# Conditioned attention, feed-forward and graph attention over sixteen batch pairs

A Trainium2 kernel in raw Bass, and a series of changes to it. Each change is traced through the code, then its result is given.

The kernel works on 32 batch items as 16 pairs, in an attention phase, a feed-forward phase and a graph-attention phase. Each engine runs its own program, made of unrolled first bodies, a `Fori` loop and unrolled last bodies, with work for later pairs started early. TensorE writes projections, scores and transposes into PSUM; ScalarE does the exponentials and many PSUM copies; VectorE does maxima, normalisation and residuals; GpSimd does elementwise work and part of the loads and stores. Order between engines comes from counting semaphores such as `proj_full`/`proj_saved`, `turn_full`/`turn_saved` and `misc_full`/`misc_saved`, whose expected values are computed from the pair and the task or unit number. Matmuls and transposes complete in program order (the Trainium skill, "TensorE: Matmul & The Clock Gate"), so one increment on the last of a group covers everything TensorE issued before it.

## The inputs

The reference program's inputs, by name, type and shape:

~~~text
x: float32 [32, 128, 128]
cond_1024: float32 [32, 128]
mask_BxSxSx11_ik0: int32 [32, 128, 128, 11]
L0_cond_W_mod: float32 [128, 768]
L0_cond_b_mod: float32 [768]
L0_cond_W_qkv: float32 [128, 3072]
L0_cond_W_out: float32 [1024, 128]
L0_cond_b_out: float32 [128]
L0_cond_W1: float32 [128, 512]
L0_cond_b1: float32 [512]
L0_cond_W2: float32 [512, 128]
L0_cond_b2: float32 [128]
L1_cond_W_self: float32 [128, 256]
L1_cond_b_self: float32 [128]
L1_cond_w_bias: float32 [11]
L1_cond_b_bias: float32 []
L1_cond_Wq: float32 [2, 128, 128]
L1_cond_bq: float32 [2, 128]
L1_cond_Wk: float32 [2, 128, 128]
L1_cond_bk: float32 [2, 128]
L1_cond_Wout: float32 [2, 16, 8, 128]
L1_cond_bout: float32 [2, 128]
~~~

## The kernel

This version passes the check below. Parts that the changes do not touch are left out, as marked.

~~~python
import numpy as np
import concourse.bass as bass
from concourse import mybir
from contextlib import ExitStack
B, T, D = 32, 128, 128
PAIRS = B // 2
HEADS, DH = 16, 64
INNER = HEADS * DH
CHUNKS = INNER // 128
MLP = 512
MCH = MLP // 128
EPS = 1e-5
QSCALE = DH ** -0.5
NG = 20
L = 11
GH, GD = 16, 8
GSCALE = float(GD) ** -0.5
NEG = -9000000000000000.0
ROWS = 3
COLS = 6
F32 = mybir.dt.float32
F32R = mybir.dt.float32r
I32 = mybir.dt.int32
ALU = mybir.AluOpType
ACT = mybir.ActivationFunctionType
AX = mybir.AxisListType
# ... lines 27 to 35 left out
def zero_wait(eng, s, value):
    if not isinstance(value, int) or value > 0:
        eng.wait_ge(s, value)
KEPT = 11
def setup_phase(nc, g, a, ctx):
    def sb(name, shape, dt=F32):
        return ctx.enter_context(nc.sbuf_tensor(name, shape, dt))
    def sem(name):
        return ctx.enter_context(nc.semaphore(name))
# ... lines 45 to 57 left out
    SPLIT = 512
    PARTS = 3 * INNER // SPLIT
    ORDER = (0, 2, 1, 3, 4, 5)
# ... lines 61 to 75 left out
    COL_OF = (0, 1, 3, 4, 5)
    ROW_OF = 2
# ... lines 78 to 157 left out
    def tensor(pe):
        pe.wait_ge(silu_steps, 3)
        pe.wait_ge(wmod_loaded, 16)
        for n, j in enumerate(COL_OF):
            last = pe.matmul(col_ps[:, n, :], w_mod[:, j, :], siluT[:], start=True, stop=True)
        last.then_inc(cols_ready, 1)
        pe.matmul(row_ps[:, 0, :], siluT[:], w_mod[:, ROW_OF, :], start=True, stop=True)
        pe.wait_ge(wself_loaded, 16)
        pe.matmul(row_ps[:, 1, :], cT[:], g.w_self[:, 1, :], start=True, stop=True).then_inc(rows_ready, 1)
        pe.wait_ge(ident_steps, 2)
# ... lines 168 to 170 left out
def attention_phase(nc, g, ctx, setup, ffn, graph):
    def sb(name, shape, dt=F32):
        return ctx.enter_context(nc.sbuf_tensor(name, shape, dt))
    def sem(name):
        return ctx.enter_context(nc.semaphore(name))
# ... lines 176 to 223 left out
    TASKS = 14
# ... lines 225 to 235 left out
    def wait_saved(eng, i, k):
        eng.wait_ge(proj_saved[k % 2], task_count(i, k))
    def wait_bank(eng, i, k):
        zero_wait(eng, proj_saved[k % 2], task_count(i, k) - 1)
    def more(i, k):
        return not isinstance(i, int) or 0 <= i + k < PAIRS
    def run_bodies(eng, body):
        body(0)
        with eng.Fori(1, PAIRS - 2) as i:
            body(i)
        body(PAIRS - 2)
        body(PAIRS - 1)
    def sync(sp):
        setup.sync(sp)
    def gpsimd(pool):
# ... lines 251 to 264 left out
        def body(i):
            if more(i, 2):
                pool.wait_ge(xhat_ready, i * 2 + 4)
                load_x(i + 2)
            if more(i, -1):
                pool.wait_ge(x1_ready, i)
                pool.dma_start(g.x1_p[i - 1], x1[:]).then_inc(x1_stored, 16)
                load_residual(i)
                pool.wait_ge(x1_stored, i * 16)
                add_bias(i)
            if more(i, 2):
                rstd_of(i + 2)
# ... lines 277 to 291 left out
        pool.wait_ge(x1_ready, PAIRS)
        pool.dma_start(g.x1_p[PAIRS - 1], x1[:]).then_inc(x1_stored, 16)
    def tensor(pe):
        def turn_x(i):
# ... lines 296 to 310 left out
        def project_v(i, k, half, b):
# ... lines 312 to 317 left out
            pe.matmul(dst, xT_lo[:, toks], g.wq_hi[:, cols], start=False,
                      stop=True).then_inc(proj_full[k % 2], 1)
        def scores(i, unit, qk_body, qk_tasks):
            par, half, b = unit % 2, unit // 2 % 2, unit % 2
            for k in qk_tasks[2:]:
                wait_saved(pe, qk_body, k)
            zero_wait(pe, exp_done, i * 32 + (unit - 1) * 8)
            for j in range(4):
                for e in range(2):
# ... lines 327 to 330 left out
            last.then_inc(scores_ready, 1)
        def turn_p(i, unit, grp):
            par = unit % 2
            pe.wait_ge(p_ready, i * 8 + (2 * unit + grp + 1))
            pe.wait_ge(turn_saved[grp], i * 8 + (2 * unit + 1) if grp == 0 else i * 4 + (unit + 1))
            for m in range(4):
                last = pe.transpose(t_ps[grp][:, m * T:m * T + T], p[:, par, 4 * grp + m, :], g.ident[:])
            last.then_inc(turn_full[grp], 1)
        def probs_v(i, unit):
            half, b = unit // 2, unit % 2
            if half:
                wait_saved(pe, i, V1[b])
            else:
                wait_saved(pe, i - 1, V0[b])
            pe.wait_ge(turn_saved[0], i * 8 + (2 * unit + 2))
            pe.wait_ge(turn_saved[1], i * 4 + (unit + 2))
            for j in range(4):
                for e in range(2):
                    head = 8 * half + 2 * j + e
                    last = pe.matmul(t_ps[0][64 * e:64 * e + 64, j * T:j * T + T],
                                     v[:, b, head * DH:head * DH + DH], pT[:, 2 * j + e, :],
                                     start=True, stop=True)
            last.then_inc(turn_full[0], 1)
        def project_out(i):
            wait_bank(pe, i, OUT)
            pe.wait_ge(turn_saved[0], i * 8 + 1)
            for b in range(2):
                for c in range(CHUNKS):
# ... lines 359 to 361 left out
        def body(i):
            nxt = more(i, 1)
            scores(i, 2, i - 1, QK1)
            turn_p(i, 0, 0)
            turn_p(i, 0, 1)
            project_v(i, V1[0], 1, 0)
            project_v(i, V1[1], 1, 1)
            if nxt:
                turn_x(i)
            probs_v(i, 0)
            if more(i, -1):
                project_out(i)
            scores(i, 3, i - 1, QK1)
            turn_p(i, 1, 0)
            if nxt:
                pe.wait_ge(xT_split, i * 2 + 4)
                project_qk(i, QK0[0])
            turn_p(i, 1, 1)
            if nxt:
                for k in QK0[1:]:
                    project_qk(i, k)
            probs_v(i, 1)
            if nxt:
                project_qk(i, QK1[0])
                scores(i, 4, i, QK0)
            turn_p(i, 2, 0)
            turn_p(i, 2, 1)
            if nxt:
                project_qk(i, QK1[1])
                project_v(i, V0[0], 0, 0)
            probs_v(i, 2)
            if nxt:
                scores(i, 5, i, QK0)
            turn_p(i, 3, 0)
            if nxt:
                project_qk(i, QK1[2])
            turn_p(i, 3, 1)
            if nxt:
                project_qk(i, QK1[3])
                project_v(i, V0[1], 0, 1)
            probs_v(i, 3)
# ... lines 403 to 423 left out
    def scalar(act):
        def save(i, k, dst):
            act.wait_ge(proj_full[k % 2], task_count(i, k))
            act.activation(dst, proj_ps[k % 2], ACT.Copy).then_inc(proj_saved[k % 2], 1)
        def save_qk(i, k):
            c = (QK0 + QK1).index(k)
            save(i, k, qk[:, c].rearrange("p w b t -> p (w b t)"))
        def save_v(i, k, half, b):
            save(i, k, v[:, b, half * 512:half * 512 + 512])
        def save_turned(i, unit):
            act.wait_ge(turn_full[1], i * 4 + (unit + 1))
            act.activation(pT[:, 4:8, :].rearrange("p m t -> p (m t)"), t_ps[1], ACT.Copy).then_inc(turn_saved[1], 1)
        def exps(i, unit, first, count):
            par = unit % 2
            if first == 0:
                act.wait_ge(max_ready, i * 4 + (unit + 1))
            for m in range(first, first + count):
                j, e = m // 2, m % 2
                act.activation(p[:, par, m, :], s_ps[par][:, e, j, :], ACT.Exp,
                               bias=neg_max[:, par, 4 * e + j:4 * e + j + 1],
                               accum_out=p_sum[:, par, m:m + 1]).then_inc(exp_done, 1)
        def body(i):
            nxt = more(i, 1)
            save_turned(i, 0)
            save_v(i, V1[0], 1, 0)
            save_v(i, V1[1], 1, 1)
            exps(i, 2, 0, 8)
            if nxt:
                save_qk(i, QK0[0])
            save_turned(i, 1)
            if nxt:
                save_qk(i, QK0[1])
            exps(i, 3, 0, 2)
            if nxt:
                save_qk(i, QK0[2])
            exps(i, 3, 2, 2)
            if nxt:
                save_qk(i, QK0[3])
            exps(i, 3, 4, 4)
            if nxt:
                save_qk(i, QK1[0])
            save_turned(i, 2)
            if nxt:
                save_qk(i, QK1[1])
                exps(i, 4, 0, 4)
                save_v(i, V0[0], 0, 0)
                exps(i, 4, 4, 4)
                save_qk(i, QK1[2])
            save_turned(i, 3)
            if nxt:
                exps(i, 5, 0, 2)
                save_qk(i, QK1[3])
                exps(i, 5, 2, 6)
                save_v(i, V0[1], 0, 1)
        setup.scalar(act)
        for k in QK0 + QK1[:2]:
            save_qk(-1, k)
        exps(0, 0, 0, 8)
        save_v(-1, V0[0], 0, 0)
# ... lines 483 to 487 left out
    def vector(dve):
        def ln_moments(i):
            dve.wait_ge(x_loaded, i * 16 + 16)
            for b in range(2):
                dve.bn_stats(stats[:, b, :], x_in[:, b, :]).then_inc(ln_stats_made, 1)
        def ln_aggregate():
            for b in range(2):
                dve.bn_aggr(meanvar[:, b, :], stats[:, b, :]).then_inc(ln_stats_made, 1)
# ... lines 496 to 500 left out
        def modulate(i):
            dve.tensor_copy(shsc[:], g.modT[:, bass.ds(i * 2 + 2, 2), 0:2]
                            if not isinstance(i, int) else g.modT[:, 2 * i + 2:2 * i + 4, 0:2]
                            ).then_inc(shsc_ready, 1)
            dve.wait_ge(shsc_ready, i + 2)
            dve.wait_ge(proj_full[0], task_count(i, XT))
            for b in range(2):
                last = dve.tensor_scalar(xT[:, b, :], proj_ps[0][:, b * T:b * T + T], shsc[:, b, 1:2],
                                         shsc[:, b, 0:1], ALU.mult, ALU.add)
            last.then_inc(proj_saved[0], 1)
            flat = xT[:].rearrange("p b t -> p (b t)")
            wait_saved(dve, i, XT)
            dve.tensor_copy(xT_hi[:], flat).then_inc(xT_split, 1)
            dve.wait_ge(xT_split, i * 2 + 3)
            dve.tensor_tensor(xT_lo[:], flat, xT_hi[:].bitcast(F32), ALU.subtract).then_inc(xT_split, 1)
        def row_max(i, unit):
            par = unit % 2
            dve.wait_ge(scores_ready, i * 4 + (unit + 1))
            dve.tensor_reduce(out=neg_max[:, par, :].rearrange("p (e j) -> p e j", e=2), in_=s_ps[par],
                              op=ALU.max, axis=AX.X, negate=True).then_inc(max_ready, 1)
        def normalise(i, unit, grp):
            par = unit % 2
            if grp == 0:
                dve.wait_ge(exp_done, i * 32 + (8 * unit + 8))
                dve.reciprocal(p_rsum[:, par, :], p_sum[:, par, :]).then_inc(rsum_ready, 1)
                dve.wait_ge(rsum_ready, i * 4 + (unit + 1))
            for m in range(4 * grp, 4 * grp + 4):
                last = dve.tensor_scalar(p[:, par, m, :], p[:, par, m, :], p_rsum[:, par, m:m + 1],
                                         None, ALU.mult)
            last.then_inc(p_ready, 1)
        def save_turned(i, unit):
            dve.wait_ge(turn_full[0], i * 8 + (2 * unit + 1))
            dve.tensor_copy(pT[:, 0:4, :].rearrange("p m t -> p (m t)"), t_ps[0]).then_inc(turn_saved[0], 1)
        def save_oT(i, unit):
            half, b = unit // 2, unit % 2
            dve.wait_ge(turn_full[0], i * 8 + (2 * unit + 2))
            dve.tensor_copy(oT[:, b, 4 * half:4 * half + 4, :].rearrange("p c t -> p (c t)"),
                            t_ps[0]).then_inc(turn_saved[0], 1)
        def residual(i):
            flat = lambda t: t[:].rearrange("p b f -> p (b f)")
            dve.wait_ge(x_gb_ready, i)
            dve.wait_ge(proj_full[1], task_count(i, OUT))
            dve.tensor_tensor(flat(gated), proj_ps[1][:, 0:2 * D], flat(gate),
                              ALU.mult).then_inc(proj_saved[1], 1)
            wait_saved(dve, i, OUT)
            dve.tensor_tensor(flat(x1), flat(gated), flat(x_gb), ALU.add).then_inc(x1_ready, 1)
        def body(i):
            nxt, second_next = more(i, 1), more(i, 2)
            row_max(i, 2)
            save_turned(i, 0)
            normalise(i, 1, 0)
            if nxt:
                modulate(i)
            normalise(i, 1, 1)
            if more(i, -1):
                residual(i)
            save_oT(i, 0)
            row_max(i, 3)
            save_turned(i, 1)
            normalise(i, 2, 0)
            normalise(i, 2, 1)
            save_oT(i, 1)
            if second_next:
                ln_moments(i + 2)
            if nxt:
                row_max(i, 4)
            if second_next:
                dve.wait_ge(ln_stats_made, i * 4 + 10)
            save_turned(i, 2)
            if second_next:
                ln_aggregate()
            normalise(i, 3, 0)
            normalise(i, 3, 1)
            save_oT(i, 2)
            if nxt:
                row_max(i, 5)
            save_turned(i, 3)
            if nxt:
                normalise(i, 4, 0)
                normalise(i, 4, 1)
            if second_next:
                ln_apply(i + 2)
            save_oT(i, 3)
        for n in range(2):
            dve.memset(neg_max[:], 0.0).then_inc(turn_saved[n], 1)
            dve.wait_ge(turn_saved[n], 1)
        part = setup.parts
        part["make_silu"](dve)
# ... lines 589 to 614 left out
def step_from(s, k):
    return Step(s.half + (s.par + k) // 2, (s.par + k) % 2)
def more(s, k):
    return not isinstance(s.n, int) or 0 <= s.n + k < PAIRS
def ffn_phase(nc, g, ctx, graph):
    def sb(name, shape, dt=F32):
        return ctx.enter_context(nc.sbuf_tensor(name, shape, dt))
    def sem(name):
        return ctx.enter_context(nc.semaphore(name))
# ... lines 624 to 663 left out
    x2_ready = sem("f_x2_ready")
    def run_bodies(eng, body, start_graph):
        for n in range(-1, 4):
            body(Step(n // 2, n % 2))
        with eng.Fori(2, PAIRS // 2 - 2) as r:
            body(Step(r, 0))
            body(Step(r, 1))
        for n in range(PAIRS - 4, PAIRS + 2):
            if n == PAIRS and start_graph:
                start_graph(eng)
            body(Step(n // 2, n % 2))
    def sync(sp):
        def load_x(s):
            sp.dma_start(x_in[:, s.par], g.x1_p[s.n]).then_inc(x_loaded[s.par], 16)
        def body(s):
            if more(s, 4):
                sp.wait_ge(xhat_ready, step_from(s, 2).n * 2 + 2)
                load_x(step_from(s, 4))
        sp.wait_ge(g.x1_stored, 2 * 16)
        load_x(Step(0, 0))
        load_x(Step(0, 1))
        sp.wait_ge(g.x1_stored, PAIRS * 16)
        body(Step(-1, 0))
        run_bodies(sp, body, None)
    def gpsimd(pool, first=False):
        def load_res(s):
            pool.dma_start(x_res[:, s.par], g.x1_p[s.n]).then_inc(res_loaded[s.par], 16)
        def rstd_of(s):
            pool.wait_ge(meanvar_made, s.n * 2 + 2)
            pool.tensor_tensor(rstd[:], meanvar[:, :, 1], ln_const[:, 0], ALU.add).then_inc(var_eps, 1)
            pool.wait_ge(var_eps, s.n + 1)
            pool.tensor_tensor(rstd[:], rstd[:], ln_const[:, 1], ALU.pow).then_inc(rstd_made, 1)
        def store(s):
            pool.wait_ge(x2_ready, s.n + 1)
            pool.dma_start(g.x2_p[s.n], x2[:, s.par]).then_inc(x2_stored[s.par], 16)
        def body(s):
            if more(s, 2):
                rstd_of(step_from(s, 2))
            if more(s, -2):
                store(step_from(s, -2))
                if more(s, 0):
                    load_res(s)
# ... lines 706 to 708 left out
            pool.wait_ge(ln_const_set, 2)
            body(Step(-1, 0))
            return
        load_res(Step(0, 0))
        load_res(Step(0, 1))
        run_bodies(pool, body, graph.parts["weigh_first"])
    def tensor(pe):
        def turn(s):
            pe.wait_ge(xhat_ready, s.n * 2 + 2)
            zero_wait(pe, modulated, s.n)
            for b in range(2):
                last = pe.transpose(turn_ps[:, b * T:b * T + T], xhat[:, b, :], g.ident[:])
            last.then_inc(turned, 1)
# ... lines 722 to 730 left out
        def output(s):
            pe.wait_ge(gelu_done, s.n * 4 + 4)
            zero_wait(pe, gated, s.n - 1)
            for c in range(MCH):
                last = pe.matmul(out_ps[s.par], g.w2[:, c, :], hT[:, s.par, c, :],
                                 start=(c == 0), stop=(c == MCH - 1))
            last.then_inc(out_full, 1)
        def turn_back(s):
            pe.wait_ge(gated, s.n + 1)
            zero_wait(pe, x2_ready, s.n)
            for b in range(2):
                last = pe.transpose(back_ps[:, b * D:b * D + D], gatedT[:, b, :], g.ident[:])
            last.then_inc(turned_back, 1)
        def body(s):
            if more(s, 0):
                hidden(s, 0)
            if more(s, 1):
                turn(step_from(s, 1))
            if more(s, 0):
                hidden(s, 2)
            if more(s, -2):
                turn_back(step_from(s, -2))
            if more(s, -1):
                output(step_from(s, -1))
        def start_graph(pe):
            pe.wait_ge(gated, PAIRS - 1)
            graph.parts["turn_first"](pe)
        run_bodies(pe, body, start_graph)
    def scalar(act):
# ... lines 760 to 764 left out
        def modulate(s):
            act.wait_ge(mod_cols_ready, s.n + 1)
            act.wait_ge(turned, s.n + 1)
            zero_wait(act, xT_split, s.n * 2)
            for b in range(2):
                last = act.activation(xT[:, b, :], turn_ps[:, b * T:b * T + T], ACT.Identity,
                                      scale=mod_cols[:, s.par, b, 3:4], bias=mod_cols[:, s.par, b, 2:3])
            last.then_inc(modulated, 1)
        def gate(s):
            act.wait_ge(gate_cols_ready, s.n + 1)
            act.wait_ge(out_full, s.n + 1)
            zero_wait(act, turned_back, s.n)
            for b in range(2):
                last = act.activation(gatedT[:, b, :], out_ps[s.par][:, b * T:b * T + T], ACT.Identity,
                                      scale=gate_cols[:, s.par, b, 4:5], bias=gate_cols[:, s.par, b, 5:6])
            last.then_inc(gated, 1)
        def body(s):
            if more(s, 0):
                gelu(s, 0)
            if more(s, 1):
                modulate(step_from(s, 1))
            if more(s, 0):
                gelu(s, 2)
            if more(s, -1):
                gate(step_from(s, -1))
        run_bodies(act, body, graph.parts["save_first"])
    def vector(dve, first=False):
        def moments(s):
# ... lines 793 to 797 left out
            for b in range(2):
                dve.bn_aggr(meanvar[:, b, :], stats[:, b, :]).then_inc(meanvar_made, 1)
        def normalise(s):
            dve.wait_ge(rstd_made, s.n + 1)
            for b in range(2):
                dve.tensor_scalar(xhat[:, b, :], x_in[:, s.par, b, :], meanvar[:, b, 0:1], rstd[:, b:b + 1],
                                  ALU.subtract, ALU.mult).then_inc(xhat_ready, 1)
# ... lines 805 to 807 left out
        def split(s):
            flat = xT[:].rearrange("p b t -> p (b t)")
            dve.wait_ge(modulated, s.n + 1)
            zero_wait(dve, hid_full, s.n * 2)
            dve.tensor_copy(xT_hi[:], flat).then_inc(xT_split, 1)
            dve.wait_ge(xT_split, s.n * 2 + 1)
            dve.tensor_tensor(xT_lo[:], flat, xT_hi[:].bitcast(F32), ALU.subtract).then_inc(xT_split, 1)
        def residual(s):
            flat = lambda t: t[:, s.par].rearrange("p b f -> p (b f)")
            dve.wait_ge(res_loaded[s.par], s.half * 16 + 16)
            zero_wait(dve, x2_stored[s.par], s.half * 16)
            dve.wait_ge(turned_back, s.n + 1)
            dve.tensor_tensor(flat(x2), back_ps, flat(x_res), ALU.add).then_inc(x2_ready, 1)
        def body(s):
            if more(s, 2):
                moments(step_from(s, 2))
            if more(s, 1):
                copy_cols(mod_cols, step_from(s, 1), mod_cols_ready)
            if more(s, -1):
                copy_cols(gate_cols, step_from(s, -1), gate_cols_ready)
            if more(s, -2):
                residual(step_from(s, -2))
            if more(s, 1):
                split(step_from(s, 1))
            if more(s, 2):
                normalise(step_from(s, 2))
# ... lines 834 to 839 left out
def graph_phase(nc, g, ctx):
    def sb(name, shape, dt=F32):
        return ctx.enter_context(nc.sbuf_tensor(name, shape, dt))
    def sem(name):
        return ctx.enter_context(nc.semaphore(name))
    def sems(name):
        return [sem(f"{name}{n}") for n in range(2)]
    HC = 128 // NG
    KC = HC * NG
    GCH = -(-GH // HC)
    HM = GH * NG
    GW = GD + 1
    BM = 2 * NG
# ... lines 853 to 856 left out
    ODD = 64
    EROWS = ODD + BM
    LP = (L + 1) // 2
# ... lines 860 to 865 left out
    label = sb("g_label", [128, BM])
    off = sb("g_off", [128, 2, BM])
    bias = sb("g_bias", [128, 2, 2, 2, NG])
    row_sum = sb("g_row_sum", [128, 2])
    nonzero = sb("g_nonzero", [128, 2])
    self_add = sb("g_self_add", [128, 2, D])
    self_nat = sb("g_self", [128, 2, 2, D])
    self_b = sb("g_self_b", [128, 2, 2, D])
    b_gsum = sb("g_b_sum", [128, D])
    xT = sb("g_xT", [128, 2 * T])
    selfT = sb("g_selfT", [128, 2, T])
    q_bias = sb("g_q_bias", [128, 2])
    qT = sb("g_qT", [128, 2, 2, T])
# ... lines 879 to 927 left out
    K, ADJ, Q, XT, V, SELF, SELFT = (0, 1, 2, 3, (4, 6), 5, 7)
    TASKS = 8
    AHEAD = {K: 1, ADJ: 1, Q: 1, XT: 2, V[0]: 1, V[1]: 1, SELF: 2, SELFT: 2}
    def task_count(s, k):
        return (s.n - AHEAD[k] + 1) * (TASKS // 2) + k // 2 + (1 if k % 2 == 0 else 4)
    def wait_saved(eng, s, k):
        eng.wait_ge(misc_saved[k % 2], task_count(s, k))
    def wait_full(eng, s, k):
        eng.wait_ge(misc_full[k % 2], task_count(s, k))
        return misc_ps[k % 2], misc_saved[k % 2]
    def wait_free(eng, s, k):
        zero_wait(eng, misc_saved[k % 2], task_count(s, k) - 1)
        return misc_ps[k % 2], misc_full[k % 2]
    def run_bodies(eng, body, start=-1):
        for n in range(start, 4):
            body(Step(n // 2, n % 2))
        with eng.Fori(2, PAIRS // 2 - 2) as r:
            body(Step(r, 0))
            body(Step(r, 1))
        for n in range(PAIRS - 4, PAIRS + 1):
            body(Step(n // 2, n % 2))
    def unit_count(s, b):
        return s.n * 2 + (b + 1)
# ... lines 951 to 965 left out
    def set_constants(dve):
# ... lines 967 to 978 left out
        dve.tensor_scalar(q_bias[:], g.gqk_b[:, 0:2], GSCALE, None, ALU.mult)
        dve.tensor_tensor(b_gsum[:], g.b_gout[:, 0:D], g.b_gout[:, D:2 * D], ALU.add).then_inc(consts_set, 1)
    def sync(sp):
        def load(s):
# ... lines 983 to 993 left out
        def body(s):
            if more(s, 4):
                done = step_from(s, 2)
                sp.wait_ge(a0_cast, done.n + 1)
                sp.wait_ge(a1_cast, done.n + 1)
                sp.wait_ge(self_add_ready, done.n * 2 + 2)
                load(step_from(s, 4))
        for n in range(2):
            sp.wait_ge(g.x2_stored[n], 16)
            load(Step(0, n))
        for n in range(2):
            sp.wait_ge(g.x2_stored[n], PAIRS // 2 * 16)
        body(Step(-1, 0))
        run_bodies(sp, body)
    def gpsimd(pool, first=False):
        def block_keys(s, b):
            if b == 0:
                wait_saved(pool, s, K)
            pool.tensor_tensor(k_block[:, s.par, b], g.blockmask[:].rearrange("p (h m) -> p h m", h=GH).unsqueeze(1)
                               .broadcast_to([128, 2, GH, NG]),
                               kT[:, :, b, :].unsqueeze(2).broadcast_to([128, 2, GH, NG]),
                               ALU.mult).then_inc(k_block_ready, 1)
        def sum_outputs(s):
            pool.wait_ge(o_ready, unit_count(s, 1))
            pool.tensor_tensor(o_sum[:], o[:, s.par, :, 0, :], o[:, s.par, :, 1, :],
                               ALU.add).then_inc(o_added, 1)
            pool.wait_ge(o_added, s.n * 2 + 1)
            pool.tensor_tensor(o_sum[:], o_sum[:], self_b[:, s.par], ALU.add).then_inc(o_added, 1)
        def add_output_bias(s):
            zero_wait(pool, o_added, s.n * 2 - 2)
            wait_saved(pool, s, SELF)
            pool.tensor_tensor(self_b[:, s.par], self_nat[:, s.par],
                               b_gsum[:].unsqueeze(1).broadcast_to([128, 2, D]), ALU.add).then_inc(self_b_ready, 1)
        def weigh_labels(s):
            pool.wait_ge(a0_cast, s.n + 1)
            pool.tensor_tensor(a0_w[:], a0_f[:], g.w_bias[:].unsqueeze(1).broadcast_to([128, BM, L]),
                               ALU.mult).then_inc(weighted, 1)
        def store(s):
            pool.wait_ge(y_ready, s.n + 1)
            pool.dma_start(g.out_p[s.n], y[:, s.par]).then_inc(y_stored[s.par], 16)
        def load_res(s):
            pool.dma_start(x_res[:, s.par], g.x2_p[s.n]).then_inc(res_loaded[s.par], 16)
        def body(s):
            if more(s, 1):
                block_keys(step_from(s, 1), 0)
                block_keys(step_from(s, 1), 1)
            if more(s, -1):
                sum_outputs(step_from(s, -1))
            if more(s, 1):
                add_output_bias(step_from(s, 1))
            if more(s, 2):
                weigh_labels(step_from(s, 2))
            if more(s, -1):
                store(step_from(s, -1))
                if more(s, 1):
                    load_res(step_from(s, 1))
        if first:
            weigh_labels(zero)
            return
        pool.wait_ge(consts_set, 1)
        body(Step(-1, 1))
        for n in range(2):
            pool.wait_ge(g.x2_stored[n], 16)
            load_res(Step(0, n))
        run_bodies(pool, body, 0)
        for n in range(2):
            pool.wait_ge(y_stored[n], PAIRS // 2 * 16)
    def tensor(pe, first=False):
        def turn_x(s):
            pe.wait_ge(x_loaded[s.par], s.half * 16 + 16)
            bank, full = wait_free(pe, s, XT)
            for b in range(2):
                last = pe.transpose(bank[:, b * T:b * T + T], x_in[:, s.par, b, :], g.ident[:])
            last.then_inc(full, 1)
        def self_features(s):
            bank, full = wait_free(pe, s, SELF)
            for b in range(2):
                last = pe.matmul(bank[:, b * D:b * D + D], xT[:, b * T:b * T + T], g.w_self[:, 0, :],
                                 start=True, stop=True)
            last.then_inc(full, 1)
        def turn_self(s):
            bank, full = wait_free(pe, s, SELFT)
            for b in range(2):
                last = pe.transpose(bank[:, b * T:b * T + T], self_nat[:, s.par, b, :], g.ident[:])
            last.then_inc(full, 1)
        def keys(s):
            wait_saved(pe, s, SELFT)
            bank, full = wait_free(pe, s, K)
            for d in range(2):
                last = pe.matmul(bank[:, d * BM:d * BM + BM], g.gqk_w[:, 2 + d, :],
                                 selfT[:, :, 0:NG], start=True, stop=True)
            last.then_inc(full, 1)
        def sum_edges(s):
            pe.wait_ge(a1_cast, s.n + 1)
            bank, full = wait_free(pe, s, ADJ)
            by_label = a1_f[:].rearrange("p (t l) -> p t l", l=L)
            for j in range(LP):
# ... lines 1091 to 1093 left out
        def queries(s):
            bank, full = wait_free(pe, s, Q)
            for d in range(2):
                last = pe.matmul(bank[:, d * 2 * T:d * 2 * T + 2 * T], g.gqk_w[:, d, :],
                                 selfT[:].rearrange("p b t -> p (b t)"), start=True, stop=True)
            last.then_inc(full, 1)
        def values(s, b):
            pe.wait_ge(kv6_ready, s.n + 1)
            bank, full = wait_free(pe, s, V[b])
            pe.matmul(bank[0:KC, 0:2 * GH * GD], kvT6[:, b].rearrange("p h m -> p (h m)"),
                      g.gout_w[:].rearrange("p d v -> p (d v)"), start=True, stop=True).then_inc(full, 1)
        def affinity(s, b):
            if b == 0:
                wait_saved(pe, s, Q)
            pe.wait_ge(k_block_ready, unit_count(s, b))
            zero_wait(pe, o_ready, unit_count(s, b) - 2)
            for d in range(2):
                last = pe.matmul(aff_ps[b][:, d].rearrange("p h m -> p (h m)"), qT[:, d, b, :],
                                 k_block[:, s.par, b, d].rearrange("p h m -> p (h m)"), start=True, stop=True)
            last.then_inc(aff_full, 1)
        def turn_w(s, b):
            pe.wait_ge(exp_done, unit_count(s, b))
            for d in range(2):
                zero_wait(pe, wT_saved[d], unit_count(s, b) - 1)
                flat = w[:, b, d].rearrange("p h m -> p (h m)")
                for c in range(GCH):
# ... lines 1120 to 1135 left out
        def body(s):
            here, nxt, second = more(s, 0), more(s, 1), more(s, 2)
            if nxt:
                keys(step_from(s, 1))
                sum_edges(step_from(s, 1))
            if here:
                turn_w(s, 0)
                affinity(s, 1)
            if nxt:
                queries(step_from(s, 1))
            if second:
                turn_x(step_from(s, 2))
            if here:
                weights_v(s, 0)
            if nxt:
                values(step_from(s, 1), 0)
            if second:
                self_features(step_from(s, 2))
            if here:
                turn_w(s, 1)
            if nxt:
                affinity(step_from(s, 1), 0)
                values(step_from(s, 1), 1)
            if second:
                turn_self(step_from(s, 2))
            if here:
                weights_v(s, 1)
# ... lines 1163 to 1169 left out
    def scalar(act, first=False):
        def cast_queries(s):
            zero_wait(act, adj_summed, s.n * 2)
            act.wait_ge(a0_loaded[s.par], s.half * 16 + 16)
            act.activation(a0_f[:].rearrange("p r l -> p (r l)"), a0_raw[:, s.par].rearrange("p b c -> p (b c)"),
                           ACT.Copy).then_inc(a0_cast, 1)
        def cast_keys(s):
            act.wait_ge(a1_loaded[s.par], s.half * 64 + 64)
            act.activation(a1_f[:], a1_raw[:, s.par], ACT.Copy).then_inc(a1_cast, 1)
        def save_xT(s):
            src, saved = wait_full(act, s, XT)
            act.activation(xT[:], src[:, 0:2 * T], ACT.Copy).then_inc(saved, 1)
        def save_selfT(s):
            src, saved = wait_full(act, s, SELFT)
            act.activation(selfT[:].rearrange("p b t -> p (b t)"), src[:, 0:2 * T], ACT.Copy).then_inc(saved, 1)
        def copy_keys(s):
            wait_saved(act, s, SELFT)
            act.activation(kvT6[:], selfT[:, :, 0:NG].unsqueeze(2).broadcast_to([128, 2, HC, NG]),
                           ACT.Copy).then_inc(kv6_ready, 1)
        def save_q(s):
            src, saved = wait_full(act, s, Q)
            for d in range(2):
                last = act.activation(qT[:, d].rearrange("p b t -> p (b t)"), src[:, d * 2 * T:d * 2 * T + 2 * T],
                                      ACT.Identity, bias=q_bias[:, d:d + 1], scale=GSCALE)
            last.then_inc(saved, 1)
        def save_k(s):
            zero_wait(act, k_block_ready, s.n * 2)
            src, saved = wait_full(act, s, K)
            for d in range(2):
                last = act.activation(kT[:, d].rearrange("p b m -> p (b m)"), src[:, d * BM:d * BM + BM],
                                      ACT.Identity, bias=g.gqk_b[:, 2 + d:3 + d])
            last.then_inc(saved, 1)
        def weights(s, b):
            act.wait_ge(shifted, unit_count(s, b))
            flat = w[:, b].rearrange("p d h m -> p (d h m)")
            act.activation(flat, flat, ACT.Exp).then_inc(exp_done, 1)
        def save_wT(s, b):
            for d in range(2):
# ... lines 1208 to 1212 left out
                act.activation(wT[0:rest, d, full_rows, :], wT_ps[d][0:rest, full_rows * T:GCH * T],
                               ACT.Copy).then_inc(wT_saved[d], 1)
        def body(s):
            here, nxt, second = more(s, 0), more(s, 1), more(s, 2)
            if nxt:
                save_k(step_from(s, 1))
            if here:
                save_wT(s, 0)
            if nxt:
                copy_keys(step_from(s, 1))
            if second:
                cast_queries(step_from(s, 2))
            if nxt:
                save_q(step_from(s, 1))
            if second:
                save_xT(step_from(s, 2))
            if here:
                weights(s, 1)
            if second:
                cast_keys(step_from(s, 2))
            if here:
                save_wT(s, 1)
            if second:
                save_selfT(step_from(s, 2))
            if nxt:
                weights(step_from(s, 1), 0)
# ... lines 1239 to 1246 left out
    def vector(dve, first=False):
        def sum_rows(s):
            dve.wait_ge(x_loaded[s.par], s.half * 16 + 16)
            dve.reduce_sum(row_sum[:], x_in[:, s.par], AX.X).then_inc(summed, 1)
        def find_nonzero(s):
            dve.wait_ge(summed, s.n + 1)
            dve.tensor_scalar(nonzero[:], row_sum[:], 0.0, None, ALU.not_equal).then_inc(nonzero_ready, 1)
        def add_self_terms(s):
            dve.wait_ge(nonzero_ready, s.n + 1)
            dve.wait_ge(q_row_loaded[s.par], s.half * 16 + 16)
            for b in range(2):
                dve.scalar_tensor_tensor(out=self_add[:, b, :], in0=q_row[:, s.par, b, :],
                                         scalar=nonzero[:, b:b + 1], in1=g.b_self[:], op0=ALU.mult,
                                         op1=ALU.add).then_inc(self_add_ready, 1)
        def save_self(s):
            dve.wait_ge(self_add_ready, s.n * 2 + 2)
            zero_wait(dve, self_b_ready, s.n - 1)
            src, saved = wait_full(dve, s, SELF)
            dve.tensor_tensor(self_nat[:, s.par], src[:, 0:2 * D].rearrange("p (b f) -> p b f", b=2), self_add[:],
                              ALU.add).then_inc(saved, 1)
        def edge_sums(s):
            dve.wait_ge(weighted, s.n + 1)
            dve.reduce_sum(cond[:], a0_f[:], AX.X).then_inc(adj_summed, 1)
            dve.reduce_sum(label[:], a0_w[:], AX.X).then_inc(adj_summed, 1)
        def edge_bias(s):
            dve.wait_ge(adj_summed, s.n * 2 + 1)
            dve.tensor_scalar(off[:, 0], cond[:], 0.0, NEG, ALU.is_le, ALU.mult).then_inc(off_ready, 1)
            src, saved = wait_full(dve, s, ADJ)
            dve.tensor_scalar(off[:, 1], src[:, BM:2 * BM], 0.0, NEG, ALU.is_le, ALU.mult).then_inc(off_ready, 1)
            dve.wait_ge(adj_summed, s.n * 2 + 2)
            dve.wait_ge(off_ready, s.n * 2 + 2)
            for d, sums in ((0, label[:]), (1, src[:, 0:BM])):
                dve.scalar_tensor_tensor(out=bias[:, s.par, d].rearrange("p b m -> p (b m)"), in0=sums,
                                         scalar=g.b_bias[:], in1=off[:, d], op0=ALU.add,
                                         op1=ALU.add).then_inc(saved if d else bias_ready, 1)
        def save_v(s, b):
            src, saved = wait_full(dve, s, V[b])
            dve.tensor_tensor(v_block[:, s.par, b, :, :, 0:GD],
                              src[0:KC, 0:2 * GH * GD].rearrange("p (d h v) -> p d h v", d=2, h=GH),
                              v_mask[:].unsqueeze(1).broadcast_to([KC, 2, GH, GD]), ALU.mult).then_inc(saved, 1)
        def add_bias(s, b):
            dve.wait_ge(aff_full, unit_count(s, b))
            if b == 0:
                wait_saved(dve, s, ADJ)
            dve.tensor_tensor(w[:, b], aff_ps[b],
                              bias[:, s.par, :, b, :].unsqueeze(2).broadcast_to([128, 2, GH, NG]),
                              ALU.add).then_inc(biased, 1)
        def shift_scores(s, b):
            rows = w[:, b].rearrange("p d h m -> p (d h) m")
            dve.wait_ge(biased, unit_count(s, b))
            dve.reduce_max(w_max[:, b], rows, AX.X).then_inc(max_ready, 1)
            dve.wait_ge(max_ready, unit_count(s, b))
            dve.tensor_tensor(rows, rows, w_max[:, b].unsqueeze(2).broadcast_to([128, 2 * GH, NG]),
                              ALU.subtract).then_inc(shifted, 1)
        def invert_sums(s, b):
            dve.wait_ge(out_full, unit_count(s, b))
            dve.reciprocal(r_sum[:, b], out_ps[b][:, :, :, GD]).then_inc(r_sum_ready, 1)
        def save_out(s, b):
            dve.wait_ge(r_sum_ready, unit_count(s, b))
            dve.tensor_tensor(o[:, s.par, b].rearrange("p d (h v) -> p d h v", h=GH), out_ps[b][:, :, :, 0:GD],
                              r_sum[:, b].unsqueeze(3).broadcast_to([128, 2, GH, GD]),
                              ALU.mult).then_inc(o_ready, 1)
        def finish(s):
            dve.wait_ge(o_added, s.n * 2 + 2)
            dve.wait_ge(res_loaded[s.par], s.half * 16 + 16)
            zero_wait(dve, y_stored[s.par], s.half * 16)
            flat = lambda t: t.rearrange("p b f -> p (b f)")
            dve.scalar_tensor_tensor(out=flat(y[:, s.par]), in0=flat(o_sum[:]), scalar=0.0,
                                     in1=flat(x_res[:, s.par]), op0=ALU.max, op1=ALU.add).then_inc(y_ready, 1)
        def body(s):
            here, nxt, second = more(s, 0), more(s, 1), more(s, 2)
            if more(s, -1):
                invert_sums(step_from(s, -1), 1)
                save_out(step_from(s, -1), 1)
            if nxt:
                edge_sums(step_from(s, 1))
                edge_bias(step_from(s, 1))
            if here:
                add_bias(s, 1)
                shift_scores(s, 1)
            if second:
                sum_rows(step_from(s, 2))
            if here:
                invert_sums(s, 0)
            if nxt:
                save_v(step_from(s, 1), 0)
            if second:
                find_nonzero(step_from(s, 2))
            if here:
                save_out(s, 0)
            if second:
                add_self_terms(step_from(s, 2))
                save_self(step_from(s, 2))
            if nxt:
                add_bias(step_from(s, 1), 0)
                save_v(step_from(s, 1), 1)
                shift_scores(step_from(s, 1), 0)
            if more(s, -1):
                finish(step_from(s, -1))
# ... lines 1346 to 1356 left out
def build(nc, a, phases):
    with ExitStack() as ctx:
        def sb(name, shape, dt=F32):
            return ctx.enter_context(nc.sbuf_tensor(name, shape, dt))
        g = Kept()
        g.rows_d = nc.dram_tensor("rows_scratch", (B, ROWS, D), F32, kind="Internal").ap()
        x1_d = nc.dram_tensor("x1_scratch", (B, T, D), F32, kind="Internal").ap()
        x2_d = nc.dram_tensor("x2_scratch", (B, T, D), F32, kind="Internal").ap()
# ... lines 1365 to 1387 left out
        g.kept_loaded = ctx.enter_context(nc.semaphore("kept_loaded"))
        g.row_steps = ctx.enter_context(nc.semaphore("row_steps"))
        g.split_ready = ctx.enter_context(nc.semaphore("split_ready"))
        g.x1_stored = ctx.enter_context(nc.semaphore("x1_stored"))
        g.x2_stored = [ctx.enter_context(nc.semaphore(f"x2_stored{n}")) for n in range(2)]
        g.early = sb("early", [128, 3 * INNER])
        g.wide = sb("wide", [128, CHUNKS * 2 * 2 * T])
        g.bank = [ctx.enter_context(nc.psum_tensor(f"banks{n}", [128, 1024], F32)) for n in range(4)]
# ... lines 1396 to 1429 left out
def kernel(**inputs):
# ... lines 1431 to 1453 left out
    for name, value in laid.items():
        value = _np.ascontiguousarray(value)
        arrays[f"in_{name}"] = value
        ap = nc.dram_tensor(f"in_{name}", value.shape, _mybir.dt.from_np(value.dtype), kind="ExternalInput").ap()
        a[name] = ap
    a["out"] = nc.dram_tensor("out_0", (B, T, D), F32, kind="ExternalOutput").ap()
# ... lines 1460 to 1463 left out
~~~

## The check

Each version is built for the chip and then run in the instruction-level simulator with its race detector on. The run must end, and the outputs must be finite and agree with the reference within bounds. A version can fail by a data race (a PSUM bank conflict among them), a semaphore race, a deadlock, NaN or inf, wrong values, a read of memory that it has not written, or a refusal by the build. The simulator fills memory that was never written with NaN and refuses most reads of bytes that still belong to an earlier tile.

## Change 1, to the kernel above

~~~diff
--- before.py
+++ after.py
@@ -430,12 +430,11 @@
             save(i, k, qk[:, c].rearrange("p w b t -> p (w b t)"))
         def save_v(i, k, half, b):
             save(i, k, v[:, b, half * 512:half * 512 + 512])
-        def save_turned(i, unit):
-            act.wait_ge(turn_full[1], i * 4 + (unit + 1))
-            act.activation(pT[:, 4:8, :].rearrange("p m t -> p (m t)"), t_ps[1], ACT.Copy).then_inc(turn_saved[1], 1)
         def exps(i, unit, first, count):
             par = unit % 2
             if first == 0:
+                if not isinstance(i, int) or i * 4 + unit >= 2:
+                    act.wait_ge(turn_full[1], i * 4 + (unit - 1))
                 act.wait_ge(max_ready, i * 4 + (unit + 1))
             for m in range(first, first + count):
                 j, e = m // 2, m % 2
@@ -444,14 +443,11 @@
                                accum_out=p_sum[:, par, m:m + 1]).then_inc(exp_done, 1)
         def body(i):
             nxt = more(i, 1)
-            save_turned(i, 0)
             save_v(i, V1[0], 1, 0)
             save_v(i, V1[1], 1, 1)
             exps(i, 2, 0, 8)
             if nxt:
                 save_qk(i, QK0[0])
-            save_turned(i, 1)
-            if nxt:
                 save_qk(i, QK0[1])
             exps(i, 3, 0, 2)
             if nxt:
@@ -462,18 +458,14 @@
             exps(i, 3, 4, 4)
             if nxt:
                 save_qk(i, QK1[0])
-            save_turned(i, 2)
-            if nxt:
                 save_qk(i, QK1[1])
                 exps(i, 4, 0, 4)
                 save_v(i, V0[0], 0, 0)
                 exps(i, 4, 4, 4)
                 save_qk(i, QK1[2])
-            save_turned(i, 3)
-            if nxt:
-                exps(i, 5, 0, 2)
+                exps(i, 5, 0, 4)
                 save_qk(i, QK1[3])
-                exps(i, 5, 2, 6)
+                exps(i, 5, 4, 4)
                 save_v(i, V0[1], 0, 1)
         setup.scalar(act)
         for k in QK0 + QK1[:2]:
@@ -528,9 +520,10 @@
                 last = dve.tensor_scalar(p[:, par, m, :], p[:, par, m, :], p_rsum[:, par, m:m + 1],
                                          None, ALU.mult)
             last.then_inc(p_ready, 1)
-        def save_turned(i, unit):
-            dve.wait_ge(turn_full[0], i * 8 + (2 * unit + 1))
-            dve.tensor_copy(pT[:, 0:4, :].rearrange("p m t -> p (m t)"), t_ps[0]).then_inc(turn_saved[0], 1)
+        def save_turned(i, unit, grp):
+            dve.wait_ge(turn_full[grp], i * 8 + (2 * unit + 1) if grp == 0 else i * 4 + (unit + 1))
+            dve.tensor_copy(pT[:, 4 * grp:4 * grp + 4, :].rearrange("p m t -> p (m t)"),
+                            t_ps[grp]).then_inc(turn_saved[grp], 1)
         def save_oT(i, unit):
             half, b = unit // 2, unit % 2
             dve.wait_ge(turn_full[0], i * 8 + (2 * unit + 2))
@@ -547,7 +540,8 @@
         def body(i):
             nxt, second_next = more(i, 1), more(i, 2)
             row_max(i, 2)
-            save_turned(i, 0)
+            save_turned(i, 0, 0)
+            save_turned(i, 0, 1)
             normalise(i, 1, 0)
             if nxt:
                 modulate(i)
@@ -556,7 +550,8 @@
                 residual(i)
             save_oT(i, 0)
             row_max(i, 3)
-            save_turned(i, 1)
+            save_turned(i, 1, 0)
+            save_turned(i, 1, 1)
             normalise(i, 2, 0)
             normalise(i, 2, 1)
             save_oT(i, 1)
@@ -564,9 +559,10 @@
                 ln_moments(i + 2)
             if nxt:
                 row_max(i, 4)
+            save_turned(i, 2, 0)
             if second_next:
                 dve.wait_ge(ln_stats_made, i * 4 + 10)
-            save_turned(i, 2)
+            save_turned(i, 2, 1)
             if second_next:
                 ln_aggregate()
             normalise(i, 3, 0)
@@ -574,7 +570,8 @@
             save_oT(i, 2)
             if nxt:
                 row_max(i, 5)
-            save_turned(i, 3)
+            save_turned(i, 3, 0)
+            save_turned(i, 3, 1)
             if nxt:
                 normalise(i, 4, 0)
                 normalise(i, 4, 1)
~~~

The change moves the copy of `t_ps[1]` into `pT[:, 4:8]` from ScalarE to VectorE and gives ScalarE's `exps` its own wait on `turn_full[1]`. Two things are to be checked: whether `exps` overwrites `p[:, par]` only after both `turn_p` groups of two units earlier have read it, and whether VectorE's waits in `save_turned(i, unit, 1)` close no cycle with TensorE and ScalarE.

`exps(i, unit, ...)` writes `p[:, par]` with `par = unit % 2`, so the slot's last TensorE readers are the two `turn_p` calls of `unit - 2`. Only group 1 raises `turn_full[1]`, once per unit, and unit `unit - 2` brings it to `i * 4 + (unit - 1)`, the value waited for. Group 0 is issued earlier and transposes complete in program order, so both reads are over. Units 0 and 1 of pair 0 have no earlier reader and skip the wait.

`turn_saved[1]` starts at 1 and gains one per `save_turned(i, unit, 1)`. Group 1 of `turn_p` therefore itself waits only for the previous unit's copy and `normalise(i, unit, 1)`, both ahead of the new wait on VectorE. In unit 1 it also follows `xT_split`, which `modulate(i)` has raised.

`scores(i, unit + 2)`, ahead of it on TensorE, waits for `exp_done` up to `unit`. Those exponentials wait for `turn_p` of units up to `unit - 2` and for `row_max` calls that VectorE has already issued, and the saves between them on ScalarE wait for projections that TensorE issued earlier. Every edge points backward, so no circle closes.

Verdict: it passes the check.

Result: the version passed the check.

## Change 2, on top of change 1

~~~diff
--- before.py
+++ after.py
@@ -709,6 +709,8 @@
         load_res(Step(0, 0))
         load_res(Step(0, 1))
         run_bodies(pool, body, graph.parts["weigh_first"])
+        for n in range(2):
+            pool.wait_ge(x2_stored[n], PAIRS // 2 * 16)
     def tensor(pe):
         def turn(s):
             pe.wait_ge(xhat_ready, s.n * 2 + 2)
@@ -866,7 +868,7 @@
     row_sum = sb("g_row_sum", [128, 2])
     nonzero = sb("g_nonzero", [128, 2])
     self_add = sb("g_self_add", [128, 2, D])
-    self_nat = sb("g_self", [128, 2, 2, D])
+    self_nat = sb("g_self", [128, 2, D])
     self_b = sb("g_self_b", [128, 2, 2, D])
     b_gsum = sb("g_b_sum", [128, D])
     xT = sb("g_xT", [128, 2 * T])
@@ -935,8 +937,8 @@
     def wait_free(eng, s, k):
         zero_wait(eng, misc_saved[k % 2], task_count(s, k) - 1)
         return misc_ps[k % 2], misc_full[k % 2]
-    def run_bodies(eng, body, start=-1):
-        for n in range(start, 4):
+    def run_bodies(eng, body):
+        for n in range(-1, 4):
             body(Step(n // 2, n % 2))
         with eng.Fori(2, PAIRS // 2 - 2) as r:
             body(Step(r, 0))
@@ -1019,7 +1021,7 @@
         def add_output_bias(s):
             zero_wait(pool, o_added, s.n * 2 - 2)
             wait_saved(pool, s, SELF)
-            pool.tensor_tensor(self_b[:, s.par], self_nat[:, s.par],
+            pool.tensor_tensor(self_b[:, s.par], self_nat[:],
                                b_gsum[:].unsqueeze(1).broadcast_to([128, 2, D]), ALU.add).then_inc(self_b_ready, 1)
         def weigh_labels(s):
             pool.wait_ge(a0_cast, s.n + 1)
@@ -1047,12 +1049,10 @@
         if first:
             weigh_labels(zero)
             return
+        load_res(zero)
+        load_res(Step(0, 1))
         pool.wait_ge(consts_set, 1)
-        body(Step(-1, 1))
-        for n in range(2):
-            pool.wait_ge(g.x2_stored[n], 16)
-            load_res(Step(0, n))
-        run_bodies(pool, body, 0)
+        run_bodies(pool, body)
         for n in range(2):
             pool.wait_ge(y_stored[n], PAIRS // 2 * 16)
     def tensor(pe, first=False):
@@ -1071,7 +1071,7 @@
         def turn_self(s):
             bank, full = wait_free(pe, s, SELFT)
             for b in range(2):
-                last = pe.transpose(bank[:, b * T:b * T + T], self_nat[:, s.par, b, :], g.ident[:])
+                last = pe.transpose(bank[:, b * T:b * T + T], self_nat[:, b, :], g.ident[:])
             last.then_inc(full, 1)
         def keys(s):
             wait_saved(pe, s, SELFT)
@@ -1190,7 +1190,6 @@
                                       ACT.Identity, bias=q_bias[:, d:d + 1], scale=GSCALE)
             last.then_inc(saved, 1)
         def save_k(s):
-            zero_wait(act, k_block_ready, s.n * 2)
             src, saved = wait_full(act, s, K)
             for d in range(2):
                 last = act.activation(kT[:, d].rearrange("p b m -> p (b m)"), src[:, d * BM:d * BM + BM],
@@ -1257,9 +1256,9 @@
                                          op1=ALU.add).then_inc(self_add_ready, 1)
         def save_self(s):
             dve.wait_ge(self_add_ready, s.n * 2 + 2)
-            zero_wait(dve, self_b_ready, s.n - 1)
+            zero_wait(dve, self_b_ready, s.n)
             src, saved = wait_full(dve, s, SELF)
-            dve.tensor_tensor(self_nat[:, s.par], src[:, 0:2 * D].rearrange("p (b f) -> p b f", b=2), self_add[:],
+            dve.tensor_tensor(self_nat[:], src[:, 0:2 * D].rearrange("p (b f) -> p b f", b=2), self_add[:],
                               ALU.add).then_inc(saved, 1)
         def edge_sums(s):
             dve.wait_ge(weighted, s.n + 1)
~~~

The change makes `self_nat` a single buffer, drops the `k_block_ready` wait from `save_k`, and puts the `x2_stored` waits at the end of the FFN's GpSimd program. Two things are to be checked: whether `turn_self` and `add_output_bias` finish reading `self_nat` before the next `save_self` writes it, and whether both `block_keys` calls of a step finish reading `kT` before the next `save_k`.

`save_self(s)` writes `self_nat` after `misc_full[1]` reaches `task_count(s, SELF)`, which is 4n + 2 for pair n. `turn_self` of pair n - 1 raises it to 4n - 1, earlier on TensorE, so its transposes have completed. `add_output_bias` raises `self_b_ready` once per pair, and the wait for `s.n` means pairs 0 to n - 1 have been read. GpSimd issues that last call in its body n - 2, the body in which VectorE waits, and it waits only for `save_self` of n - 1 and `sum_outputs` of n - 3, whose `o_ready` input comes at the top of VectorE's body; the `block_keys` calls ahead of it need `save_k` of n - 1, the first call of ScalarE's body n - 2. Both readers finish and nothing circles.

`save_k(s)` waits for `keys(s)`, which waits for `save_selfT(s)`, which follows `turn_self(s)`, which follows `save_self(s)`. That one waits for `add_output_bias` of n - 1, issued on GpSimd after both `block_keys` calls of n - 1. Each Q7 core finishes its share of one instruction before the next, and completion needs all eight cores (the Trainium skill, "GPSIMD Engine Reference"). Both reads of `kT` have therefore ended before the overwrite. The first residual loads lost their own `x2_stored` waits, but GpSimd now waits for all the stores at the end of its FFN program, before them.

Verdict: it passes the check.

Result: the version passed the check.

## Change 3, on top of change 2

~~~diff
--- before.py
+++ after.py
@@ -868,7 +868,7 @@
     row_sum = sb("g_row_sum", [128, 2])
     nonzero = sb("g_nonzero", [128, 2])
     self_add = sb("g_self_add", [128, 2, D])
-    self_nat = sb("g_self", [128, 2, D])
+    self_nat = sb("g_self", [128, 2, 2, D])
     self_b = sb("g_self_b", [128, 2, 2, D])
     b_gsum = sb("g_b_sum", [128, D])
     xT = sb("g_xT", [128, 2 * T])
@@ -1021,7 +1021,7 @@
         def add_output_bias(s):
             zero_wait(pool, o_added, s.n * 2 - 2)
             wait_saved(pool, s, SELF)
-            pool.tensor_tensor(self_b[:, s.par], self_nat[:],
+            pool.tensor_tensor(self_b[:, s.par], self_nat[:, s.par],
                                b_gsum[:].unsqueeze(1).broadcast_to([128, 2, D]), ALU.add).then_inc(self_b_ready, 1)
         def weigh_labels(s):
             pool.wait_ge(a0_cast, s.n + 1)
@@ -1071,7 +1071,7 @@
         def turn_self(s):
             bank, full = wait_free(pe, s, SELFT)
             for b in range(2):
-                last = pe.transpose(bank[:, b * T:b * T + T], self_nat[:, b, :], g.ident[:])
+                last = pe.transpose(bank[:, b * T:b * T + T], self_nat[:, s.par, b, :], g.ident[:])
             last.then_inc(full, 1)
         def keys(s):
             wait_saved(pe, s, SELFT)
@@ -1256,9 +1256,9 @@
                                          op1=ALU.add).then_inc(self_add_ready, 1)
         def save_self(s):
             dve.wait_ge(self_add_ready, s.n * 2 + 2)
-            zero_wait(dve, self_b_ready, s.n)
+            zero_wait(dve, self_b_ready, s.n - 1)
             src, saved = wait_full(dve, s, SELF)
-            dve.tensor_tensor(self_nat[:], src[:, 0:2 * D].rearrange("p (b f) -> p b f", b=2), self_add[:],
+            dve.tensor_tensor(self_nat[:, s.par], src[:, 0:2 * D].rearrange("p (b f) -> p b f", b=2), self_add[:],
                               ALU.add).then_inc(saved, 1)
         def edge_sums(s):
             dve.wait_ge(weighted, s.n + 1)
~~~

The change gives `self_nat` two slots indexed by `s.par` and lets `save_self` wait for `self_b_ready` at `s.n - 1` instead of `s.n`. Two things are to be checked: whether `block_keys(s, 1)` is ordered before the next step's `save_k` overwrites `kT`, and whether both readers of a `self_nat` slot finish before `save_self` writes that slot again.

`kT` has one copy, and `save_k(s)` waits only for `misc_full[0]`. Take pair 1: `task_count` gives 5, raised by `keys(Step(0, 1))` at the top of TensorE's body 0. Before that, TensorE ran `affinity` for pair 0, b = 0, which waited for `k_block_ready` at 1, so `block_keys(s, 0)` has finished. `affinity(s, 1)`, which waits for 2, stands after `keys` in body 0 and proves nothing here.

The other way round runs from `keys` back through `save_selfT`, `turn_self` and `save_self` to `self_b_ready`. With `s.n - 1` the value for pair 1 is 0, and `zero_wait` emits nothing. For later pairs it reaches only `add_output_bias` of n - 2, one GpSimd body before `block_keys` of n - 1. So GpSimd may still be reading `kT[:, :, 1, :]` for pair 0 while ScalarE writes pair 1 into `kT`.

The `self_nat` slots hold: `self_b_ready` at n - 1 covers pair n - 2, and `misc_full[1]` at 4n + 2 follows that pair's `turn_self`. The unordered overwrite of `kT` remains.

Verdict: it fails with a data race.

Result: the version failed with a data race.

~~~text
RaceCondition: Single-core race (core 0)
WRITE(g_kT) without proper synchronization with prior op READ(g_kT) which is Pool instruction #219, but this WRITE is only synchronized with Pool instructions through #218.
Prior Instruction I-572 :  PL TensorTensor out=[dt.float32@g_k_block_set+640:[[2560, 128], [1, 640]]] in=[dt.float32@blockmask_set:[[320, 128], [0, 2], [1, 320]], dt.float32@g_kT_set+20:[[80, 128], [40, 2], [0, 16], [1, 20]]] op=AluOpType.mult  update:S[g_k_block_ready]++1
Current Instruction I-3516 : ACT Activation wait:S[g_misc_full0]>=5 out=[dt.float32@g_kT_set:[[80, 128], [1, 40]]] in=[dt.float32@banks3_set+512:[[1024, 128], [1, 40]], dt.float32@gqk_b_set+2:[[4, 128], [1, 1]], 1, 0] func=ActivationFunctionType.Identity 
~~~

## Change 4, on top of change 2

~~~diff
--- before.py
+++ after.py
@@ -868,7 +868,7 @@
     row_sum = sb("g_row_sum", [128, 2])
     nonzero = sb("g_nonzero", [128, 2])
     self_add = sb("g_self_add", [128, 2, D])
-    self_nat = sb("g_self", [128, 2, D])
+    self_nat = sb("g_self", [128, 2, 2, D])
     self_b = sb("g_self_b", [128, 2, 2, D])
     b_gsum = sb("g_b_sum", [128, D])
     xT = sb("g_xT", [128, 2 * T])
@@ -1021,7 +1021,7 @@
         def add_output_bias(s):
             zero_wait(pool, o_added, s.n * 2 - 2)
             wait_saved(pool, s, SELF)
-            pool.tensor_tensor(self_b[:, s.par], self_nat[:],
+            pool.tensor_tensor(self_b[:, s.par], self_nat[:, s.par],
                                b_gsum[:].unsqueeze(1).broadcast_to([128, 2, D]), ALU.add).then_inc(self_b_ready, 1)
         def weigh_labels(s):
             pool.wait_ge(a0_cast, s.n + 1)
@@ -1071,7 +1071,7 @@
         def turn_self(s):
             bank, full = wait_free(pe, s, SELFT)
             for b in range(2):
-                last = pe.transpose(bank[:, b * T:b * T + T], self_nat[:, b, :], g.ident[:])
+                last = pe.transpose(bank[:, b * T:b * T + T], self_nat[:, s.par, b, :], g.ident[:])
             last.then_inc(full, 1)
         def keys(s):
             wait_saved(pe, s, SELFT)
@@ -1190,6 +1190,7 @@
                                       ACT.Identity, bias=q_bias[:, d:d + 1], scale=GSCALE)
             last.then_inc(saved, 1)
         def save_k(s):
+            zero_wait(act, k_block_ready, s.n * 2)
             src, saved = wait_full(act, s, K)
             for d in range(2):
                 last = act.activation(kT[:, d].rearrange("p b m -> p (b m)"), src[:, d * BM:d * BM + BM],
@@ -1256,25 +1257,30 @@
                                          op1=ALU.add).then_inc(self_add_ready, 1)
         def save_self(s):
             dve.wait_ge(self_add_ready, s.n * 2 + 2)
-            zero_wait(dve, self_b_ready, s.n)
+            zero_wait(dve, self_b_ready, s.n - 1)
             src, saved = wait_full(dve, s, SELF)
-            dve.tensor_tensor(self_nat[:], src[:, 0:2 * D].rearrange("p (b f) -> p b f", b=2), self_add[:],
+            dve.tensor_tensor(self_nat[:, s.par], src[:, 0:2 * D].rearrange("p (b f) -> p b f", b=2), self_add[:],
                               ALU.add).then_inc(saved, 1)
         def edge_sums(s):
             dve.wait_ge(weighted, s.n + 1)
+            dve.reduce_sum(label[:], a0_w[:], AX.X).then_inc(adj_summed, 1)
             dve.reduce_sum(cond[:], a0_f[:], AX.X).then_inc(adj_summed, 1)
-            dve.reduce_sum(label[:], a0_w[:], AX.X).then_inc(adj_summed, 1)
         def edge_bias(s):
-            dve.wait_ge(adj_summed, s.n * 2 + 1)
+            dve.wait_ge(adj_summed, s.n * 2 + 2)
             dve.tensor_scalar(off[:, 0], cond[:], 0.0, NEG, ALU.is_le, ALU.mult).then_inc(off_ready, 1)
             src, saved = wait_full(dve, s, ADJ)
             dve.tensor_scalar(off[:, 1], src[:, BM:2 * BM], 0.0, NEG, ALU.is_le, ALU.mult).then_inc(off_ready, 1)
-            dve.wait_ge(adj_summed, s.n * 2 + 2)
             dve.wait_ge(off_ready, s.n * 2 + 2)
             for d, sums in ((0, label[:]), (1, src[:, 0:BM])):
                 dve.scalar_tensor_tensor(out=bias[:, s.par, d].rearrange("p b m -> p (b m)"), in0=sums,
                                          scalar=g.b_bias[:], in1=off[:, d], op0=ALU.add,
                                          op1=ALU.add).then_inc(saved if d else bias_ready, 1)
+        def save_k(s):
+            src, saved = wait_full(dve, s, K)
+            for d in range(2):
+                last = dve.tensor_scalar(kT[:, d].rearrange("p b m -> p (b m)"), src[:, d * BM:d * BM + BM],
+                                         g.gqk_b[:, 2 + d:3 + d], None, ALU.add)
+            last.then_inc(saved, 1)
         def save_v(s, b):
             src, saved = wait_full(dve, s, V[b])
             dve.tensor_tensor(v_block[:, s.par, b, :, :, 0:GD],
@@ -1294,10 +1300,9 @@
             dve.wait_ge(max_ready, unit_count(s, b))
             dve.tensor_tensor(rows, rows, w_max[:, b].unsqueeze(2).broadcast_to([128, 2 * GH, NG]),
                               ALU.subtract).then_inc(shifted, 1)
-        def invert_sums(s, b):
+        def save_out(s, b):
             dve.wait_ge(out_full, unit_count(s, b))
             dve.reciprocal(r_sum[:, b], out_ps[b][:, :, :, GD]).then_inc(r_sum_ready, 1)
-        def save_out(s, b):
             dve.wait_ge(r_sum_ready, unit_count(s, b))
             dve.tensor_tensor(o[:, s.par, b].rearrange("p d (h v) -> p d h v", h=GH), out_ps[b][:, :, :, 0:GD],
                               r_sum[:, b].unsqueeze(3).broadcast_to([128, 2, GH, GD]),
@@ -1312,18 +1317,16 @@
         def body(s):
             here, nxt, second = more(s, 0), more(s, 1), more(s, 2)
             if more(s, -1):
-                invert_sums(step_from(s, -1), 1)
                 save_out(step_from(s, -1), 1)
             if nxt:
+                save_k(step_from(s, 1))
                 edge_sums(step_from(s, 1))
                 edge_bias(step_from(s, 1))
             if here:
                 add_bias(s, 1)
                 shift_scores(s, 1)
-            if second:
-                sum_rows(step_from(s, 2))
             if here:
-                invert_sums(s, 0)
+                save_out(s, 0)
             if nxt:
                 save_v(step_from(s, 1), 0)
             if second:
~~~

The change double-buffers `self_nat`, adds and calls a VectorE `save_k`, adds a wait to ScalarE's, swaps the edge reductions, merges `invert_sums` into `save_out`, and removes the body's `sum_rows` call. Two things are to be checked: whether each K task writes `kT` and increments `misc_saved[0]` exactly once, and whether `summed` reaches the count that every `find_nonzero` waits for.

ScalarE's body still calls `save_k(step_from(s, 1))`, and VectorE's body now calls its own `save_k` on the same step. In body -1 both handle pair 0: each waits for `misc_full[0]` at `task_count` = 0 * 4 + 0 + 1 = 1, then reads columns 0 to 79 of `misc_ps[0]` and writes `kT`. ScalarE's added `zero_wait(act, k_block_ready, s.n * 2)` has value 0 and emits nothing. The one `keys` increment releases both engines, and no line orders one against the other.

The reads share one PSUM bank on all partitions. Two engines on one bank and quadrant collide on the chip, reads against reads included (the Trainium skill, "PSUM — Partial Sum Buffer"). `misc_saved[0]` also rises twice for this one task.

The body's `sum_rows` had raised `summed` for pairs 1 to 15, and now `find_nonzero` of pair 1 waits for 2 without it. `save_out(s, 0)` is also called twice per body. `save_k` is VectorE's first call in body -1, ahead of `find_nonzero`, and `save_out(s, 0)` starts in body 0, so the bank conflict comes first.

Verdict: it fails with a data race.

Result: the version failed with a data race.

~~~text
PsumBankConflict: PSUM bank conflict (core 0): Activation READ(banks3) and the earlier DVE READ(banks3) both use PSUM bank 7, partitions 0-31, and nothing orders them: the earlier instruction is DVE instruction #1289 and engine Activation is only synchronized with DVE instructions through #1286. Two engines may not access one 2048-byte PSUM bank within the same 32-partition quadrant at the same time, reads included and whether or not their bytes overlap (here partitions 0-127 on DVE and 0-127 on Activation): the bank is one single-ported RAM per partition and the hardware does not arbitrate. On trn2 the NEFF runs to completion and NRT reports TRAINIUM_NC_ERROR_TYPE_PSUM_COLLISION (NRT_EXEC_COMPLETED_WITH_ERR, code 1004), a colliding read can return corrupted data and a colliding Activation or DVE write is mostly dropped; measured for every pairing of a PE write, an Activation read or write and a DVE read or write in one block, clean across quadrants and across banks. Order the two with a semaphore wait, or put them on different banks. (neuron-cc's scheduler fences such pairs, in a pass concourse does not run; Tile serializes the accesses to each PSUM bank.)
[cut]
~~~
